# Rescheduling of the x loads in phase A and phase B0, and of the DVE norm work in phase B0

A Trainium2 kernel in raw Bass, reviewed for correctness before it was run.

## The reference

~~~python
import numpy as np
import jax
import jax.numpy as jnp
def _softmax(x, axis=-1):
    return jax.nn.softmax(x, axis=axis)
def _gelu(x):
    return jax.nn.gelu(x, approximate=True)
def _silu(x):
    return jax.nn.silu(x)
def _sigmoid(x):
    return jax.nn.sigmoid(x)
def _layernorm(x, axis=-1, eps=1e-05):
    m = jnp.mean(x, axis=axis, keepdims=True)
    v = jnp.var(x, axis=axis, keepdims=True)
    return (x - m) / jnp.sqrt(v + eps)
def _scatter_add(tgt, idx, src, axis=0):
    return tgt.at[idx].add(src)
def _segment_sum(src, seg, n):
    return jax.ops.segment_sum(src, seg, n)
kernel_name = 'mk_conv_seq_d1_conv_nhwc192_r2_188ace'
def setup_inputs(seed: int=0):
    np.random.seed(seed)
    _w = jnp.asarray
    def _rec_inputs():
        import jax
        import jax.numpy as jnp
        _gk = jax.random.key(seed)
        x = -0.0002221 + 1 * jax.random.normal(jax.random.fold_in(_gk, 1), (8, 64, 64, 96), jnp.float32)
        return x
    x = _rec_inputs()
    def _L0_conv_setup():
        import jax, jax.numpy as jnp
        import numpy as np
        B, HH, WW, E = (8, 64, 64, 96)
        NH = 8
        D1 = 3 * E // NH * NH
        HD = D1 // NH
        RPE = 256
        LAYERS = 3
        EPS = 1e-08
        def srms(x):
            d = x.shape[-1]
            norm = jnp.linalg.norm(x, axis=-1, keepdims=True)
            return x / (norm * d ** (-0.5) + EPS)
        def rpe_net(idx, pos_w, pos_b, lw, lb, out_w, out_b):
            h = idx @ pos_w.T + pos_b
            for i in range(LAYERS):
                h = jax.nn.relu(srms(h)) @ lw[i].T + lb[i]
            h = jax.nn.relu(srms(h)) @ out_w.T + out_b
            return h.reshape(idx.shape[0], NH, HD).transpose(1, 0, 2)
        def tno(v, axis, pos_w, pos_b, lw, lb, out_w, out_b):
            n = v.shape[axis]
            z = jnp.zeros((1,), jnp.float32)
            p = jnp.arange(1, n, dtype=jnp.float32)
            idx = jnp.concatenate([z, p, z, -p[::-1]]).reshape(-1, 1)
            a = rpe_net(idx, pos_w, pos_b, lw, lb, out_w, out_b)
            ak = a[:, None, :, :] if axis == -2 else a[:, :, None, :]
            y = jnp.fft.rfft(v, 2 * n, axis=axis)
            af = jnp.fft.rfft(ak, 2 * n, axis=axis)
            out = jnp.fft.irfft(af * y, 2 * n, axis=axis)
            return out[..., :n, :] if axis == -2 else out[..., :n, :, :]
        key = jax.random.key(seed)
        ks = jax.random.split(key, 19)
        s = 0.02
        rn = lambda k, shape, sc=s: jax.random.normal(k, shape, dtype=jnp.float32) * sc
        inp = {'x': jax.random.normal(ks[0], (B, HH, WW, E), dtype=jnp.float32), 'u_w': rn(ks[1], (D1, E)), 'u_b': rn(ks[2], (D1,)), 'v_w': rn(ks[3], (D1, E)), 'v_b': rn(ks[4], (D1,)), 'o_w': rn(ks[5], (E, D1)), 'o_b': rn(ks[6], (E,))}
        for i, name in enumerate(['rpe1', 'rpe2']):
            off = 7 + i * 6
            inp[name + '_pos_w'] = rn(ks[off], (RPE, 1), 0.5)
            inp[name + '_pos_b'] = rn(ks[off + 1], (RPE,), 0.5)
            inp[name + '_lw'] = rn(ks[off + 2], (LAYERS, RPE, RPE))
            inp[name + '_lb'] = rn(ks[off + 3], (LAYERS, RPE))
            inp[name + '_out_w'] = rn(ks[off + 4], (NH * HD, RPE))
            inp[name + '_out_b'] = rn(ks[off + 5], (NH * HD,))
        inp['H'] = HH
        inp['W'] = WW
        return inp
    _L0_conv_all = _L0_conv_setup()
    _L0_conv_in = {k: v for k, v in _L0_conv_all.items() if k in ('u_w', 'u_b', 'v_w', 'v_b', 'o_w', 'o_b', 'rpe1_pos_w', 'rpe1_pos_b', 'rpe1_lw', 'rpe1_lb', 'rpe1_out_w', 'rpe1_out_b', 'rpe2_pos_w', 'rpe2_pos_b', 'rpe2_lw', 'rpe2_lb', 'rpe2_out_w', 'rpe2_out_b')}
    del _L0_conv_all
    return {'x': x, 'L0_conv_u_w': _L0_conv_in['u_w'], 'L0_conv_u_b': _L0_conv_in['u_b'], 'L0_conv_v_w': _L0_conv_in['v_w'], 'L0_conv_v_b': _L0_conv_in['v_b'], 'L0_conv_o_w': _L0_conv_in['o_w'], 'L0_conv_o_b': _L0_conv_in['o_b'], 'L0_conv_rpe1_pos_w': _L0_conv_in['rpe1_pos_w'], 'L0_conv_rpe1_pos_b': _L0_conv_in['rpe1_pos_b'], 'L0_conv_rpe1_lw': _L0_conv_in['rpe1_lw'], 'L0_conv_rpe1_lb': _L0_conv_in['rpe1_lb'], 'L0_conv_rpe1_out_w': _L0_conv_in['rpe1_out_w'], 'L0_conv_rpe1_out_b': _L0_conv_in['rpe1_out_b'], 'L0_conv_rpe2_pos_w': _L0_conv_in['rpe2_pos_w'], 'L0_conv_rpe2_pos_b': _L0_conv_in['rpe2_pos_b'], 'L0_conv_rpe2_lw': _L0_conv_in['rpe2_lw'], 'L0_conv_rpe2_lb': _L0_conv_in['rpe2_lb'], 'L0_conv_rpe2_out_w': _L0_conv_in['rpe2_out_w'], 'L0_conv_rpe2_out_b': _L0_conv_in['rpe2_out_b']}
def reference(x, L0_conv_u_w, L0_conv_u_b, L0_conv_v_w, L0_conv_v_b, L0_conv_o_w, L0_conv_o_b, L0_conv_rpe1_pos_w, L0_conv_rpe1_pos_b, L0_conv_rpe1_lw, L0_conv_rpe1_lb, L0_conv_rpe1_out_w, L0_conv_rpe1_out_b, L0_conv_rpe2_pos_w, L0_conv_rpe2_pos_b, L0_conv_rpe2_lw, L0_conv_rpe2_lb, L0_conv_rpe2_out_w, L0_conv_rpe2_out_b):
    import jax
    import jax.numpy as jnp
    def _L0_conv_ref(x, u_w, u_b, v_w, v_b, o_w, o_b, rpe1_pos_w, rpe1_pos_b, rpe1_lw, rpe1_lb, rpe1_out_w, rpe1_out_b, rpe2_pos_w, rpe2_pos_b, rpe2_lw, rpe2_lb, rpe2_out_w, rpe2_out_b, H, W):
        import jax, jax.numpy as jnp
        import numpy as np
        B, HH, WW, E = (8, 64, 64, 96)
        NH = 8
        D1 = 3 * E // NH * NH
        HD = D1 // NH
        RPE = 256
        LAYERS = 3
        EPS = 1e-08
        def srms(x):
            d = x.shape[-1]
            norm = jnp.linalg.norm(x, axis=-1, keepdims=True)
            return x / (norm * d ** (-0.5) + EPS)
        def rpe_net(idx, pos_w, pos_b, lw, lb, out_w, out_b):
            h = idx @ pos_w.T + pos_b
            for i in range(LAYERS):
                h = jax.nn.relu(srms(h)) @ lw[i].T + lb[i]
            h = jax.nn.relu(srms(h)) @ out_w.T + out_b
            return h.reshape(idx.shape[0], NH, HD).transpose(1, 0, 2)
        def tno(v, axis, pos_w, pos_b, lw, lb, out_w, out_b):
            n = v.shape[axis]
            z = jnp.zeros((1,), jnp.float32)
            p = jnp.arange(1, n, dtype=jnp.float32)
            idx = jnp.concatenate([z, p, z, -p[::-1]]).reshape(-1, 1)
            a = rpe_net(idx, pos_w, pos_b, lw, lb, out_w, out_b)
            ak = a[:, None, :, :] if axis == -2 else a[:, :, None, :]
            y = jnp.fft.rfft(v, 2 * n, axis=axis)
            af = jnp.fft.rfft(ak, 2 * n, axis=axis)
            out = jnp.fft.irfft(af * y, 2 * n, axis=axis)
            return out[..., :n, :] if axis == -2 else out[..., :n, :, :]
        shortcut = x
        xn = srms(x)
        u = jax.nn.silu(xn @ u_w.T + u_b)
        v = jax.nn.silu(xn @ v_w.T + v_b)
        b = v.shape[0]
        v = v.reshape(b, H, W, NH, HD).transpose(0, 3, 1, 2, 4)
        out = tno(v, -3, rpe2_pos_w, rpe2_pos_b, rpe2_lw, rpe2_lb, rpe2_out_w, rpe2_out_b) + tno(v, -2, rpe1_pos_w, rpe1_pos_b, rpe1_lw, rpe1_lb, rpe1_out_w, rpe1_out_b)
        out = out.transpose(0, 2, 3, 1, 4).reshape(b, H, W, NH * HD)
        out = u * out
        return out @ o_w.T + o_b + shortcut
    def _gn(v, G=32, eps=1e-05):
        B_, H_, W_, C_ = v.shape
        g = v.reshape(B_, H_, W_, G, C_ // G)
        m = jnp.mean(g, axis=(1, 2, 4), keepdims=True)
        s = jnp.var(g, axis=(1, 2, 4), keepdims=True)
        return ((g - m) / jnp.sqrt(s + eps)).reshape(v.shape)
    def _ln_c(v, eps=1e-06):
        m = jnp.mean(v, axis=-1, keepdims=True)
        s = jnp.var(v, axis=-1, keepdims=True)
        return (v - m) / jnp.sqrt(s + eps)
    def _ln_t(v, eps=1e-05):
        m = jnp.mean(v, axis=-1, keepdims=True)
        s = jnp.var(v, axis=-1, keepdims=True)
        return (v - m) / jnp.sqrt(s + eps)
    def _to_tokens(v):
        B_, H_, W_, C_ = v.shape
        return v.reshape(B_, H_ * W_, C_)
    def _from_tokens(t, like):
        return t.reshape(like.shape)
    x = _L0_conv_ref(x, L0_conv_u_w, L0_conv_u_b, L0_conv_v_w, L0_conv_v_b, L0_conv_o_w, L0_conv_o_b, L0_conv_rpe1_pos_w, L0_conv_rpe1_pos_b, L0_conv_rpe1_lw, L0_conv_rpe1_lb, L0_conv_rpe1_out_w, L0_conv_rpe1_out_b, L0_conv_rpe2_pos_w, L0_conv_rpe2_pos_b, L0_conv_rpe2_lw, L0_conv_rpe2_lb, L0_conv_rpe2_out_w, L0_conv_rpe2_out_b, 64, 64)
    return x
_drawn_inputs = setup_inputs
def setup_inputs(seed=0):
    import zlib
    import numpy as np
    out = dict(_drawn_inputs(seed))
    spreads = {}
    factors = {'L0_conv_u_w': 4.766,
     'L0_conv_u_b': 8.0,
     'L0_conv_v_w': 6.346,
     'L0_conv_v_b': 8.0,
     'L0_conv_o_w': 4.664,
     'L0_conv_o_b': 100.458,
     'L0_conv_rpe1_pos_w': 8.0,
     'L0_conv_rpe1_pos_b': 8.0,
     'L0_conv_rpe1_lw': 7.778,
     'L0_conv_rpe1_lb': 8.0,
     'L0_conv_rpe1_out_w': 6.69,
     'L0_conv_rpe1_out_b': 8.0,
     'L0_conv_rpe2_pos_w': 8.0,
     'L0_conv_rpe2_pos_b': 8.0,
     'L0_conv_rpe2_lw': 7.816,
     'L0_conv_rpe2_lb': 8.0,
     'L0_conv_rpe2_out_w': 6.11,
     'L0_conv_rpe2_out_b': 8.0}
    for name, (base, spread) in spreads.items():
        noise = np.random.default_rng([zlib.crc32(name.encode()), seed]).standard_normal(out[name].shape)
        drawn = base * np.exp(spread * noise) if base else spread * noise
        out[name] = jnp.asarray(drawn.astype(out[name].dtype))
    for name, factor in factors.items():
        out[name] = (out[name] * factor).astype(out[name].dtype)
    return out
~~~

## The kernel before

This version passed the check below.

Parts that the change does not touch are left out, as marked.

~~~python
import itertools
import concourse.bass as bass
from concourse import mybir
from contextlib import ExitStack
IMAGES, HEIGHT, WIDTH, E = 8, 64, 64, 96
D = 288
RPE, LAYERS = 256, 3
EPS = 1e-8
P = 128
H = P // 2
NB = 4
STEPS = HEIGHT // 2
HALVES = IMAGES // NB
ALL_STEPS = HALVES * STEPS
KE = E + 1
NCH = D // E
UNIT = 8
UNITS = D // UNIT
RC = RPE // P
TOK = NB * P
CH = 4
CHUNKS = STEPS // CH
PAIRS = 4
NORM_STEPS = 2
STAGES = 3
YSETS = 3
EARLY = 256
ROOT_GUESS = 0x1FBD1DF5
def tno_kernel(nc, x, x_eT, u_wT, u_b, v_wT, v_b, o_wT, o_b, pos_w, pos_b, lwT, lb, out_wT, out_b, out):
    f32, f32r, i32 = mybir.dt.float32, mybir.dt.float32r, mybir.dt.int32
    ALU, ACT, AX = mybir.AluOpType, mybir.ActivationFunctionType, mybir.AxisListType
    ctx = ExitStack()
    with ctx:
# ... lines 34 to 36 left out
        V_BYTES = STEPS * D * NB * 4
# ... lines 38 to 44 left out
        V = V_BYTES
        U_BYTES = D * NB * 4
# ... lines 47 to 49 left out
        XHL = [22528, 28160]
# ... lines 51 to 71 left out
        K = V + 53120
# ... lines 73 to 82 left out
        ps = ctx.enter_context(nc.psum_tensor("ps", [P, 8, 512], f32))
        X_BANK, O_BANK, Y_BANK = 6, 7, 4
        VT_BANK = 4
        SET_BANK = [0, 2, 6]
        u_dram = nc.dram_tensor("u_dram", (HALVES, STEPS, P, D * NB), f32, kind="Internal").ap()
        a_dram = nc.dram_tensor("a_dram", (2, UNITS, P, UNIT), f32, kind="Internal").ap()
        def sem(name):
            return ctx.enter_context(nc.semaphore(name))
# ... lines 91 to 93 left out
        pos_loaded, rpe_loaded = sem("pos_loaded"), sem("rpe_loaded")
        zeroed, consts_ready, positions = sem("zeroed"), sem("consts_ready"), sem("positions")
        dve_chain, norm_chain = sem("dve_chain"), sem("norm_chain")
        rpe_squared, rpe_summed, rpe_diag = sem("rpe_squared"), sem("rpe_summed"), sem("rpe_diag")
        rpe_spread, rpe_normed, rpe_layer = sem("rpe_spread"), sem("rpe_normed"), sem("rpe_layer")
        a_ready, a_stored = sem("a_ready"), sem("a_stored")
        xn_loaded, squared, norms_summed, norms_ready = (
            sem("xn_loaded"), sem("squared"), sem("norms_summed"), sem("norms_ready"))
        xa_loaded = [sem(f"xa_loaded{k}") for k in range(2)]
        x_scaled, x_transposed, xh_ready, xl_ready = (
            sem("x_scaled"), sem("x_transposed"), sem("xh_ready"), sem("xl_ready"))
        projected, silu_done = sem("projected"), sem("silu_done")
        rows_set, g_rows_set = sem("rows_set"), sem("g_rows_set")
        ua_stored = [sem(f"ua_stored{k}") for k in range(2)]
        ub_stored = sem("ub_stored")
        u_loaded = [sem(f"u_loaded{k}") for k in range(CH)]
        ug_part, ug_ready, y_transposed = sem("ug_part"), sem("ug_ready"), sem("y_transposed")
        gh_ready, gl_ready = sem("gh_ready"), sem("gl_ready")
        o_projected, o_ready = sem("o_projected"), sem("o_ready")
        xe_loaded = [[sem(f"xe_loaded{h}{k}") for k in range((2, CH)[h])] for h in range(2)]
        o_stored = [[sem(f"o_stored{h}{k}") for k in range((2, CH)[h])] for h in range(2)]
        stage_loaded = [sem(f"stage_loaded{k}") for k in range(STAGES)]
        toepA_ready, toepB_ready = sem("toepA_ready"), sem("toepB_ready")
        vt_transposed, vt_ready = sem("vt_transposed"), sem("vt_ready")
        a_done, rows_half, conv_done = sem("a_done"), sem("rows_half"), sem("conv_done")
        y_nat, y_cross = sem("y_nat"), sem("y_cross")
        def wait(engine, semaphore, count):
            if isinstance(count, int) and count <= 0:
                return
            engine.wait_ge(semaphore, count)
        def chunks(engine, body, alone=1, after=None, tail=2):
            for c in range(alone):
                body(c, c == 0, False)
            if after:
                after()
            with engine.Fori(alone, CHUNKS - tail) as c:
                body(c, False, False)
            for c in range(CHUNKS - tail, CHUNKS):
                body(c, False, c == CHUNKS - 1)
        def conv_through(engine, half, unit):
            engine.wait_ge(y_nat, UNITS * half + unit + 1)
            engine.wait_ge(y_cross, 2 * (UNITS * half + unit + 1))
        block = ctx.enter_context(nc.Block())
        @block.sync
        def _(sp):
            def rows_of(half, step, steps, i):
                j, first = step // (STEPS // 2), STEPS * half + 2 * (step % (STEPS // 2))
                return x[first:first + 2 * steps].rearrange("s (q c) (j i e) -> j i c (s q) e", q=2, j=2, i=2)[j, i]
            def tokens_of(array, half, step):
                j, first = step // (STEPS // 2), STEPS * half + 2 * (step % (STEPS // 2))
                return array[first:first + 2].rearrange("s e (j m) -> j e s m", j=2)[j]
            def load_x_all(c):
                wait(sp, x_all_loaded, 32 * c)
                for i in range(2):
                    sp.dma_start(x_all[H * i:H * i + H, CH * c:CH * (c + 1)].rearrange("p s n e -> p (s n) e"),
                                 rows_of(0, CH * c, CH, i)).then_inc(x_all_loaded, 16)
            load_x_all(0)
            sp.dma_start(r_pw[:, 0], pos_w).then_inc(pos_loaded, 16)
            sp.dma_start(r_pw[:, 1], pos_b).then_inc(pos_loaded, 16)
            sp.dma_start(w_raw[0:E, 0], v_wT).then_inc(weights_loaded, 16)
            sp.dma_start(w_raw[E:KE, 0], v_b).then_inc(weights_loaded, 16)
            sp.dma_start(w_raw[0:E, 1], u_wT).then_inc(weights_loaded, 16)
            sp.dma_start(w_raw[E:KE, 1], u_b).then_inc(weights_loaded, 16)
            load_x_all(1)
            sp.dma_start(r_lb[:], lb).then_inc(rpe_loaded, 16)
            for n in range(2):
                sp.dma_start(r_lw[:, n], lwT[n].rearrange("l (c p) o -> p l c o", p=P)).then_inc(rpe_loaded, 16)
                sp.dma_start(r_ow[:, n], out_wT[n].rearrange("(c p) o -> p c o", p=P)).then_inc(rpe_loaded, 16)
                sp.dma_start(r_ob[0:1, n], out_b[n:n + 1, :]).then_inc(rpe_loaded, 16)
            for c in range(2, CHUNKS):
                load_x_all(c)
            sp.dma_start(wo_raw[0:E], o_wT.rearrange("(k c) e -> c k e", c=E)).then_inc(wo_loaded, 16)
            sp.dma_start(wo_raw[E:KE, 0], o_b).then_inc(wo_loaded, 16)
            def store_a():
                sp.wait_ge(a_ready, 2)
                for n in range(2):
                    sp.dma_start(a_dram[n].rearrange("u k c -> k u c"),
                                 r_a[:, n].rearrange("p (u c) -> p u c", c=UNIT)).then_inc(a_stored, 16)
            def load_norms(j):
                wait(sp, norms_summed, CHUNKS + j)
                for i in range(2):
                    sp.dma_start(x_n[H * i:H * i + H], rows_of(1, NORM_STEPS * j, NORM_STEPS, i)).then_inc(xn_loaded, 16)
            def load_xa(t, r):
                for i in range(2):
                    sp.dma_start(xa[r % 2][H * i:H * i + H], rows_of(1, t, 1, i)).then_inc(xa_loaded[r % 2], 16)
            def load_u(half, t, r):
                sp.dma_start(u_in[:, r % CH].rearrange("p n c -> p (n c)"),
                             u_dram[half, bass.ds(t, 1)].rearrange("s p m -> p (s m)")).then_inc(u_loaded[r % CH], 16)
            def store_u(half, t, source, stored):
                sp.wait_ge(silu_done, PAIRS * (STEPS * half + t) + PAIRS)
                sp.dma_start(u_dram[half, bass.ds(t, 1)].rearrange("s p m -> p (s m)"),
                             source.rearrange("p n c -> p (n c)")).then_inc(stored, 16)
            def load_xe(half, t, r):
                k = r % (2, CH)[half]
                sp.dma_start((x_e, x_e1)[half][:, k].rearrange("e (s m) -> e s m", s=2), tokens_of(x_eT, half, t)
                             ).then_inc(xe_loaded[half][k], 16)
            def store_out(half, t, r):
                k = r % (2, CH)[half]
                sp.wait_ge(o_ready, STEPS * half + t + 1)
                sp.dma_start(tokens_of(out, half, t), (x_e, x_e1)[half][:, k].rearrange("e (s m) -> e s m", s=2)
                             ).then_inc(o_stored[half][k], 16)
            def load_stage(half, n):
                k = n % STAGES
                if n >= STAGES:
                    sp.wait_ge(toepA_ready, UNITS * half + n - STAGES + 1)
                    sp.wait_ge(toepB_ready, UNITS * half + n - STAGES + 1)
                src = a_dram[0, n]
                runs = bass.AP(src.tensor, src.offset, [[UNIT, H], [UNITS * P * UNIT, 2], [1, H * UNIT]])
                for i in range(2):
                    sp.dma_start(stage[k][H * i:H * i + H].rearrange("p a k c -> p a (k c)"), runs
                                 ).then_inc(stage_loaded[k], 16)
            def after_networks():
                store_a()
                sp.wait_ge(a_stored, 32)
                load_stage(0, 0)
            def phase_a(c, first, last):
                for r in range(CH):
                    store_u(0, CH * c + r, u_in[:, r % 2], ua_stored[r % 2])
            for c in range(CHUNKS):
                if c == LAYERS + 1:
                    after_networks()
                phase_a(c, c == 0, c == CHUNKS - 1)
            def phase_c(half):
                extra = {}
                if half == 0:
                    sp.wait_ge(norms_summed, CHUNKS)
                    load_stage(0, 1)
                    load_stage(0, 2)
                    sp.wait_ge(wo_split, 4)
                    load_norms(0)
                    extra[12] = lambda: load_norms(1)
                    extra[24] = lambda: load_norms(2)
                else:
                    sp.wait_ge(y_transposed, NCH * STEPS)
                    load_stage(1, 2)
                    sp.wait_ge(o_projected, STEPS)
                    load_stage(1, 1)
                for n in range(STAGES, UNITS):
                    load_stage(half, n)
                    if n in extra:
                        extra[n]()
                    if n == 4:
                        for k in range(2):
                            if half == 0:
                                sp.wait_ge(ua_stored[k], 16 * (STEPS // 2))
                            else:
                                sp.wait_ge(ub_stored, 16 * STEPS)
                            load_u(half, k, k)
                    if n == 6:
                        if half:
                            for k in range(2):
                                sp.wait_ge(o_stored[0][k], 16 * (STEPS // 2))
                        else:
                            load_xa(0, 0)
                        for k in range((2, CH)[half]):
                            load_xe(half, k, k)
                sp.wait_ge(toepA_ready, UNITS * half + UNITS)
                sp.wait_ge(toepB_ready, UNITS * half + UNITS)
                load_u(half, 2, 2)
                load_u(half, 3, 3)
                if half == 0:
                    sp.wait_ge(conv_done, 2 * UNITS)
                    load_xa(1, 1)
            def phase_b0():
                def body(c, first, last):
                    for r in range(CH):
                        t = CH * c + r
                        if not (first and r == 0) and not (last and r > 0):
                            sp.wait_ge(y_transposed, NCH * t)
                            load_u(0, t + 3, r + 3)
                        if not (last and r >= CH - 2):
                            sp.wait_ge(x_transposed, STEPS + t + 1)
                            load_xa(t + 2, r)
                        if not first or r >= 2:
                            sp.wait_ge(o_stored[0][r % 2], 32 * c + 16 * (r // 2))
                            load_xe(0, t, r)
                        if not (first and r == 0):
                            store_out(0, t - 1, r + 1)
                        if r % 2 and not (isinstance(c, int) and 2 * c + r // 2 + 3 >= CHUNKS * 2):
                            load_norms(2 * c + (r // 2 + 3))
                        store_u(1, t, u_out, ub_stored)
                for c in range(CHUNKS):
                    body(c, c == 0, c == CHUNKS - 1)
                sp.wait_ge(y_transposed, NCH * (STEPS - 1))
                load_stage(1, 0)
                store_out(0, STEPS - 1, STEPS - 1)
            def phase_b1():
                def body(c, first, last):
                    for r in range(CH):
                        t = CH * c + r
                        if not (first and r == 0) and not (last and r > 0):
                            sp.wait_ge(y_transposed, NCH * STEPS + NCH * t)
                            load_u(1, t + 3, r + 3)
                        if not (first and r < CH - 1) and not (last and r == CH - 1):
                            up = (r + 1) // CH
                            sp.wait_ge(o_stored[1][(r + 1) % CH], 16 * c + 16 * up)
                            load_xe(1, t + 1, r + 1)
                        if not first or r >= 2:
                            store_out(1, t - 2, r + 2)
                for c in range(CHUNKS):
                    body(c, c == 0, c == CHUNKS - 1)
                for t in range(STEPS - 2, STEPS):
                    store_out(1, t, t)
            phase_c(0)
            phase_b0()
            phase_c(1)
            phase_b1()
            for k in range(2):
                sp.wait_ge(o_stored[0][k], 16 * (STEPS // 2))
            for k in range(CH):
                sp.wait_ge(o_stored[1][k], 16 * (STEPS // CH))
        @block.gpsimd
        def _(pool):
            nc.gpsimd.memset(ident[:], 0.0).then_inc(zeroed, 1)
            nc.gpsimd.memset(r_ones[:], 1.0).then_inc(zeroed, 1)
            pool.wait_ge(zeroed, 2)
            nc.gpsimd.affine_select(out=ident[:], in_=ident[:], compare_op=ALU.not_equal, fill=1.0, base=0,
                                    pattern=[[-1, P]], channel_multiplier=1).then_inc(consts_ready, 1)
            nc.gpsimd.iota(r_posi[:], pattern=[[-1, P]], base=WIDTH - 1, channel_multiplier=0).then_inc(positions, 1)
            pool.wait_ge(positions, 1)
            nc.gpsimd.tensor_copy(r_pos[:], r_posi[:]).then_inc(positions, 1)
            def scale(xs, source, r):
                factor = rn[:, bass.ds(xs * NB, NB)].unsqueeze(2).to_broadcast([P, NB, E])
                nc.gpsimd.tensor_tensor(out=xa[r % 2][:], in0=source, in1=factor, op=ALU.mult).then_inc(x_scaled, 1)
            def scale_a0(t, c, r):
                pool.wait_ge(norms_ready, c + 1)
                wait(pool, x_transposed, t - 1)
                scale(t, x_all[:, bass.ds(t, 1)].rearrange("p s n e -> p (s n) e"), r)
            def scale_a1(t, loads, pair, r):
                pool.wait_ge(norms_ready, CHUNKS + pair + 1)
                pool.wait_ge(xa_loaded[r % 2], 32 * loads)
                scale(STEPS + t, xa[r % 2][:], r)
            def square(source, target):
                nc.gpsimd.tensor_tensor(out=target, in0=source, in1=source, op=ALU.mult).then_inc(squared, 1)
            def square_a0(c, r):
                if r == 0:
                    pool.wait_ge(x_all_loaded, 32 * (c + 1))
                    wait(pool, norms_summed, c)
                square(x_all[:, bass.ds(CH * c + r, 1)].rearrange("p s n e -> p (s n) e"),
                       x_sq[:, NB * r:NB * (r + 1)])
            def square_a1(j):
                pool.wait_ge(xn_loaded, 32 * (j + 1))
                square(x_n[:], x_n[:])
            for r in range(2):
                square_a0(0, r)
            for r in range(CH - 2):
                square_a0(1, r)
            def phase_a(c, first, last):
                for r in range(CH):
                    scale_a0(CH * c + r, c, r)
                    if first and r == 0:
# ... lines 345 to 348 left out
                        square_a0(1, CH - 1)
                    if not (isinstance(c, int) and c >= CHUNKS - 2):
                        for k in ((), (0,), (1,), (2, 3))[r]:
                            square_a0(c + 2, k)
# ... lines 353 to 356 left out
            def gate(half, t, r, loads, start=0, end=D):
                pool.wait_ge(u_loaded[r % CH], 16 * CHUNKS * half + 16 * loads)
                tile = u_in[:, r % CH, :, start:end]
                return nc.gpsimd.tensor_tensor(
# ... lines 361 to 369 left out
            def body0(c, first, last):
                for r in range(CH):
                    t = CH * c + r
                    if not (last and r == CH - 1):
                        gate(0, t + 1, r + 1, c + 1 + (r + 1) // CH).then_inc(ug_ready, 1)
                    if not (last and r >= CH - 2):
                        scale_a1(t + 2, 2 * c + (r // 2 + 2), 2 * c + (r // 2 + 1), r)
                    if r % 2 and not (isinstance(c, int) and 2 * c + r // 2 + 3 >= 2 * CHUNKS):
                        square_a1(2 * c + (r // 2 + 3))
            chunks(pool, body0)
            open_b(1)
            def body1(c, first, last):
                for r in range(CH):
                    if not (last and r == CH - 1):
                        gate(1, CH * c + (r + 1), r + 1, c + 1 + (r + 1) // CH).then_inc(ug_ready, 1)
            chunks(pool, body1)
        @block.scalar
        def _(act):
            def high_x(xs, r, bank=X_BANK):
                act.wait_ge(x_transposed, xs + 1)
                wait(act, projected, PAIRS * (xs - 1))
                nc.scalar.copy(xh[r % 2][0:E], ps[0:E, bank]).then_inc(xh_ready, 1)
# ... lines 392 to 407 left out
            def phase_a(c, first, last):
                for r in range(CH):
                    t = CH * c + r
                    if not (last and r == CH - 1):
                        high_x(t + 1, r + 1)
                    for pair in range(2):
# ... lines 414 to 417 left out
            def phase_c(half):
                def evacuate_vt(n):
                    N = UNITS * half + n
# ... lines 421 to 436 left out
            def body0(c, first, last):
                for r in range(CH):
                    t = CH * c + r
                    start = first and r == 0
                    if not start and not (last and r == CH - 1):
                        high_x(STEPS + t + 1, r + 1)
                    banks = [Y_BANK + (NCH * r + k) % 2 for k in range(NCH)]
                    if start:
                        for pair in range(2):
                            silu_v(1, t, pair)
                    for k in range(2):
                        high_g(t, k, banks[k], g, t)
                    if not start:
                        for pair in range(2):
                            silu_v(1, t, pair)
                    high_g(t, 2, banks[2], g, t)
                    for pair in range(2):
                        silu_u(1, t, pair, u_out, ub_stored, 16 * t)
# ... lines 455 to 466 left out
        def _(dve):
# ... lines 468 to 495 left out
            def norms(first_step, steps, batch, layer=None):
# ... lines 497 to 503 left out
                def piece(k):
                    if k == 0:
                        dve.wait_ge(norms_summed, batch + 1)
                        if layer is not None:
                            dve.wait_ge(rpe_summed, layer + 1)
                            nc.vector.tensor_scalar(total[:, cols:wide], ps[:, 7, 0:2 * P:P], 1.0 / RPE, None, ALU.mult)
                    else:
                        dve.wait_ge(norm_chain, links * batch + k)
                    small[k]().then_inc(norm_chain if k < links else norms_ready, 1)
                    if k == links and layer is not None:
                        link(nc.vector.reciprocal(inv[:, cols:wide], root[:, cols:wide]))
                        for n in range(2):
# ... lines 516 to 523 left out
            def sum_a1(j):
                sum_squares(NORM_STEPS, x_n[:], CHUNKS + j, CH * CHUNKS + j + 1)
            def norms_a0(c, layer=None):
                return norms(CH * c, CH, c, layer)
            def norms_a1(j):
                return norms(STEPS + NORM_STEPS * j, NORM_STEPS, CHUNKS + j)
            def run(pieces):
                for piece in pieces:
                    piece()
# ... lines 533 to 559 left out
            sum_a0(0)
            run(norms_a0(0))
            rpe_square()
            dve.wait_ge(weights_loaded, 4 * 16)
# ... lines 564 to 569 left out
            def phase_a(c, first, last):
                networks = isinstance(c, int) and c <= LAYERS
                for r in range(CH):
                    if not (last and r == CH - 1):
                        low_x(CH * c + (r + 1), r + 1)
                    if r == 0 and not last:
                        pieces = norms_a0(c + 1, c if networks else None)
                    if r < 2 and not last:
                        half_way = len(pieces) // 2
                        run(pieces[half_way * r:half_way * (r + 1)])
                    if networks and r == 2:
                        rpe_norm(c)
                    if networks and r == 3:
                        rpe_finish(c)
                    if r == 3 and not (isinstance(c, int) and c >= CHUNKS - 2):
                        sum_a0(c + 2)
            sum_a0(1)
            chunks(dve, phase_a, LAYERS + 1)
            dve.wait_ge(wo_loaded, 2 * 16)
            for n, (w, raw) in enumerate(((wo[0:E], wo_raw[0:E]), (wo[E:KE, :, 0:1], wo_raw[E:KE, 0:1]))):
                nc.vector.tensor_copy(w[:, 0], raw).then_inc(wo_split, 1)
                dve.wait_ge(wo_split, 2 * n + 1)
                nc.vector.tensor_tensor(out=w[:, 1], in0=raw, in1=w[:, 0].bitcast(f32), op=ALU.subtract).then_inc(wo_split, 1)
            def phase_c(half):
                def toeplitz(axis, n):
                    N = UNITS * half + n
                    dve.wait_ge(stage_loaded[n % STAGES], 32 * ((UNITS // STAGES) * half + n // STAGES + 1))
                    target = (toepA, toepB)[axis][n % 2]
                    nc.vector.tensor_copy(target[:], stage[n % STAGES][:, axis].rearrange("p k c -> p c k")[:, :, ::-1]
                                          ).then_inc((toepA_ready, toepB_ready)[axis], 1)
                def evacuate_crossed(n):
                    for k in range(2):
                        to, of = slice(H * k, H * k + H), slice(H - H * k, P - H * k)
                        nc.vector.tensor_copy(
                            v[to, :, UNIT * n + NB:UNIT * n + UNIT],
                            ps[of, SET_BANK[n % YSETS] + 1].rearrange("p (c m) -> p m c", m=P)
                        ).then_inc(y_cross, 1)
                toeplitz(0, 0)
                if half:
                    add_x(0, STEPS - 1, STEPS - 1, 16 * (STEPS // 2))
                dve.wait_ge(projected, PAIRS * STEPS * (half + 1))
                toeplitz(1, 0)
                toeplitz(0, 1)
                dve.wait_ge(x_transposed, STEPS * (half + 1))
                if half:
                    dve.wait_ge(ub_stored, 16 * STEPS)
                toeplitz(1, 1)
                for n in range(UNITS):
                    if n + 2 < UNITS:
                        dve.wait_ge(a_done, 2 * (UNITS * half + n + 1))
                        toeplitz(0, n + 2)
                    dve.wait_ge(conv_done, 2 * (UNITS * half + n + 1))
                    evacuate_crossed(n)
                    if n + 2 < UNITS:
                        toeplitz(1, n + 2)
                    if half == 0 and n in (6, 16):
                        sum_a1((n - 6) // 10)
                        run(norms_a1((n - 6) // 10))
                    if half == 0 and n == UNITS - 2:
                        low_x(STEPS, 0, VT_BANK)
            def set_rows(half, tiles):
                dve.wait_ge(conv_done, 2 * UNITS * (half + 1))
                for tile in tiles:
                    for k, value in enumerate((1.0, 0.0)):
                        nc.vector.memset(tile[E:KE, k, 0].bitcast(f32), value).then_inc(g_rows_set, 1)
            def low_g(m, k, bank, tile):
                dve.wait_ge(gh_ready, NCH * m + (k + 1))
                nc.vector.tensor_tensor(out=tile[0:E, 1, k], in0=ps[0:E, bank], in1=tile[0:E, 0, k].bitcast(f32),
                                        op=ALU.subtract).then_inc(gl_ready, 1)
            def add_x(half, t, r, loads):
                k = r % (2, CH)[half]
                tile = (x_e, x_e1)[half][:, k]
                dve.wait_ge(xe_loaded[half][k], loads)
                dve.wait_ge(o_projected, STEPS * half + t + 1)
                bank = O_BANK if half == 0 else 6 + r % 2
                nc.vector.tensor_tensor(out=tile, in0=ps[0:E, bank], in1=tile, op=ALU.add).then_inc(o_ready, 1)
            def body0(c, first, last):
                for r in range(CH):
                    t = CH * c + r
                    start = first and r == 0
                    if not start and not (last and r == CH - 1):
                        low_x(STEPS + t + 1, r + 1)
                    banks = [Y_BANK + (NCH * r + k) % 2 for k in range(NCH)]
                    between = iter(())
                    if r % 2 == 0 and not last:
                        j = 2 * c + (r // 2 + 2)
                        sum_a1(j)
                        between = iter(norms_a1(j))
                    low_g(t, 0, banks[0], g)
                    run(itertools.islice(between, 2))
                    low_g(t, 1, banks[1], g)
                    if not start:
                        add_x(0, t - 1, r + 1, 32 * c + 16 * ((r - 1) // 2) + 16)
                    run(itertools.islice(between, 6))
                    low_g(t, 2, banks[2], g)
                    run(between)
                    if start:
                        low_x(STEPS + 1, 1)
            def body1(c, first, last):
                for r in range(CH):
                    t = CH * c + r
                    if not first or r >= 2:
                        add_x(1, t - 2, r + 2, 16 * c + (16 if r >= 2 else 0))
                    for k in range(NCH):
                        low_g(STEPS + t, k, NCH * (r % 2) + k, g1[r % 2])
            phase_c(0)
            set_rows(0, [g])
            for tile, value in ((xh[1], 1.0), (xl[1], 0.0)):
                nc.vector.memset(tile[E:KE].bitcast(f32), value).then_inc(rows_set, 1)
            chunks(dve, body0)
            phase_c(1)
            set_rows(1, g1)
            chunks(dve, body1)
            for t in range(STEPS - 2, STEPS):
                add_x(1, t, t, 16 * CHUNKS)
        @block.tensor
        def _(pe):
            def rpe_part(layer, r):
                if r == 0:
                    if layer == 0:
                        pe.wait_ge(rpe_loaded, 7 * 16)
                        pe.wait_ge(zeroed, 2)
                    pe.wait_ge(rpe_squared, layer + 1)
                    for n in range(2):
                        for c in range(RC):
                            last = nc.tensor.matmul(ps[:, 7, n * P:(n + 1) * P], r_sq[:, n, c], r_ones[:],
                                                    start=(c == 0), stop=(c == RC - 1))
                    last.then_inc(rpe_summed, 1)
                elif r == 2:
                    pe.wait_ge(rpe_diag, 2 * (layer + 1))
                    for n in range(2):
                        last = nc.tensor.matmul(ps[:, 4, n * P:(n + 1) * P], r_ones[:], r_diag[:, n],
                                                start=True, stop=True)
                    last.then_inc(rpe_spread, 1)
                elif r == 3:
                    pe.wait_ge(rpe_normed, RC * (layer + 1))
                    for n in range(2):
                        if layer < LAYERS:
                            for o in range(RC):
                                for c in range(RC):
                                    last = nc.tensor.matmul(ps[:, 5, (RC * n + o) * P:(RC * n + o + 1) * P],
                                                            r_lw[:, n, layer, c, o * P:(o + 1) * P], r_in[:, n, c],
                                                            start=(c == 0), stop=(c == RC - 1))
                        else:
                            for c in range(RC):
                                nc.tensor.matmul(ps[:, 4 + n, 0:D], r_in[:, n, c], r_ow[:, n, c],
                                                 start=(c == 0), stop=False)
                            last = nc.tensor.matmul(ps[:, 4 + n, 0:D], r_ones[0:1], r_ob[0:1, n], start=False, stop=True)
                    last.then_inc(rpe_layer, 1)
            SPLIT = ((0, 0), (1, 0), (0, 1))
            def transpose_x(xs, r, bank=X_BANK):
                pe.wait_ge(x_scaled, xs + 1)
                wait(pe, xl_ready, xs)
                for n in range(NB):
                    last = nc.tensor.transpose(ps[0:E, bank, n * P:(n + 1) * P], xa[r % 2][:, n], ident[:])
                last.then_inc(x_transposed, 1)
            def project(xs, r, pair):
                pe.wait_ge(xl_ready, xs + 1)
                wait(pe, silu_done, PAIRS * xs + (pair - 1))
                w = (wv, wu)[pair // 2]
                for n in range(2 * (pair % 2), 2 * (pair % 2) + 2):
                    for k, (xp, wp) in enumerate(SPLIT):
                        last = nc.tensor.matmul(ps[:, n, 0:D], (xh, xl)[xp][r % 2][:, n * P:(n + 1) * P],
# ... lines 733 to 757 left out
            def phase_a(c, first, last):
                for r in range(CH):
                    t = CH * c + r
                    if not (last and r == CH - 1):
                        transpose_x(t + 1, r + 1)
                    if isinstance(c, int) and c <= LAYERS:
                        rpe_part(c, r)
                    for pair in range(PAIRS):
                        project(t, r, pair)
            chunks(pe, phase_a, LAYERS + 1)
            def phase_c(half):
                def transpose_v(n):
                    N = UNITS * half + n
# ... lines 771 to 777 left out
                def along_columns(n):
                    N = UNITS * half + n
# ... lines 780 to 791 left out
                def along_rows(n, part):
                    N = UNITS * half + n
# ... lines 794 to 827 left out
            def body0(c, first, last):
                for r in range(CH):
                    t = CH * c + r
                    xs = STEPS + t
                    start = first and r == 0
                    banks = [Y_BANK + (NCH * r + k) % 2 for k in range(NCH)]
                    if start:
                        conv_through(pe, 0, UNITS - 2)
                        for pair in range(2):
                            project(xs, r, pair)
                        conv_through(pe, 0, UNITS - 1)
                    elif not (last and r == CH - 1):
                        transpose_x(xs + 1, r + 1)
                    for k in range(2):
                        transpose_g(0, t, r, k, banks[k], 0 if start else NCH * t + (k - 1))
                    if not start:
                        if first and r == 1:
                            pe.wait_ge(rows_set, 6)
                        for pair in range(2):
                            project(xs, r, pair)
                    transpose_g(0, t, r, 2, banks[2], NCH * t + 1)
                    project(xs, r, 2)
                    if start:
# ... lines 851 to 856 left out
            def body1(c, first, last):
                for r in range(CH):
# ... lines 859 to 863 left out
                    if first and r == 1:
                        pe.wait_ge(g_rows_set, 6)
                    if not (first and r == 0):
                        project_out(STEPS + t - 1, g1[(r + 1) % 2], 6 + (r + 1) % 2, 0 if first and r < 3 else STEPS + t - 2)
            phase_c(0)
# ... lines 869 to 872 left out
def kernel(**inputs):
# ... lines 874 to 893 left out
    for name, a in arrays.items():
        a = _np.ascontiguousarray(a)
        ins[f"in_{name}"] = a
        args.append(nc.dram_tensor(f"in_{name}", a.shape, _mybir.dt.from_np(a.dtype), kind="ExternalInput").ap())
    args.append(nc.dram_tensor("out_0", (ALL_STEPS, E, TOK), _mybir.dt.float32, kind="ExternalOutput").ap())
# ... lines 899 to 903 left out
~~~

## The change

The change spreads the up-front `x_all` loads over phase A, so that early stores and weight loads do not queue behind all eight chunks. In phase B0 it moves the second half's `xa` prefetch to a later transpose count and one step further ahead, so SP asks for step `t + 3` once step `t + 1` has been transposed. It also issues the norm loads on even steps. On the Vector engine, the first two `low_g` calls and `add_x` now come before the sum of squares and the norm pieces, which shortens the path to the output projection.

~~~diff
--- before.py
+++ after.py
@@ -159,10 +159,9 @@
             for n in range(2):
                 sp.dma_start(r_lw[:, n], lwT[n].rearrange("l (c p) o -> p l c o", p=P)).then_inc(rpe_loaded, 16)
                 sp.dma_start(r_ow[:, n], out_wT[n].rearrange("(c p) o -> p c o", p=P)).then_inc(rpe_loaded, 16)
                 sp.dma_start(r_ob[0:1, n], out_b[n:n + 1, :]).then_inc(rpe_loaded, 16)
-            for c in range(2, CHUNKS):
-                load_x_all(c)
+            load_x_all(2)
             sp.dma_start(wo_raw[0:E], o_wT.rearrange("(k c) e -> c k e", c=E)).then_inc(wo_loaded, 16)
             sp.dma_start(wo_raw[E:KE, 0], o_b).then_inc(wo_loaded, 16)
             def store_a():
                 sp.wait_ge(a_ready, 2)
@@ -206,8 +205,10 @@
                 store_a()
                 sp.wait_ge(a_stored, 32)
                 load_stage(0, 0)
             def phase_a(c, first, last):
+                if c + 3 < CHUNKS:
+                    load_x_all(c + 3)
                 for r in range(CH):
                     store_u(0, CH * c + r, u_in[:, r % 2], ua_stored[r % 2])
             for c in range(CHUNKS):
                 if c == LAYERS + 1:
@@ -260,17 +261,17 @@
                         t = CH * c + r
                         if not (first and r == 0) and not (last and r > 0):
                             sp.wait_ge(y_transposed, NCH * t)
                             load_u(0, t + 3, r + 3)
-                        if not (last and r >= CH - 2):
-                            sp.wait_ge(x_transposed, STEPS + t + 1)
-                            load_xa(t + 2, r)
+                        if t + 3 < STEPS:
+                            sp.wait_ge(x_transposed, STEPS + t + 2)
+                            load_xa(t + 3, r + 1)
                         if not first or r >= 2:
                             sp.wait_ge(o_stored[0][r % 2], 32 * c + 16 * (r // 2))
                             load_xe(0, t, r)
                         if not (first and r == 0):
                             store_out(0, t - 1, r + 1)
-                        if r % 2 and not (isinstance(c, int) and 2 * c + r // 2 + 3 >= CHUNKS * 2):
+                        if r % 2 == 0 and 2 * c + r // 2 + 3 < CHUNKS * 2:
                             load_norms(2 * c + (r // 2 + 3))
                         store_u(1, t, u_out, ub_stored)
                 for c in range(CHUNKS):
                     body(c, c == 0, c == CHUNKS - 1)
@@ -650,18 +651,17 @@
                     if not start and not (last and r == CH - 1):
                         low_x(STEPS + t + 1, r + 1)
                     banks = [Y_BANK + (NCH * r + k) % 2 for k in range(NCH)]
                     between = iter(())
+                    low_g(t, 0, banks[0], g)
+                    low_g(t, 1, banks[1], g)
+                    if not start:
+                        add_x(0, t - 1, r + 1, 32 * c + 16 * ((r - 1) // 2) + 16)
                     if r % 2 == 0 and not last:
                         j = 2 * c + (r // 2 + 2)
                         sum_a1(j)
                         between = iter(norms_a1(j))
-                    low_g(t, 0, banks[0], g)
-                    run(itertools.islice(between, 2))
-                    low_g(t, 1, banks[1], g)
-                    if not start:
-                        add_x(0, t - 1, r + 1, 32 * c + 16 * ((r - 1) // 2) + 16)
-                    run(itertools.islice(between, 6))
+                    run(itertools.islice(between, 4))
                     low_g(t, 2, banks[2], g)
                     run(between)
                     if start:
                         low_x(STEPS + 1, 1)
~~~

## The check

The check is the build for the chip, then a run in the instruction-level simulator with its race detector on. The run must end, and the outputs must be finite and agree with the reference within bounds. The ways it can end:

A. it passes
B. a data race: two accesses to the same memory (SBUF, PSUM or DRAM) that nothing orders, a PSUM bank conflict among them
C. a semaphore race: a wait that different increments can meet, or an increment or clear that is not ordered with a wait and can change what the wait sees
D. deadlock or hang: instructions wait on each other for ever, whether the build finds the cycle, the simulator stops, or the run times out
E. NaN or inf turns up in an output or on the way
F. wrong values: finite, but they differ from the reference by more than the check allows
G. a read of memory that was never written or still holds another tile's data, or an access out of bounds
H. the build refuses the kernel: no space, an operand or instruction that the hardware rules do not allow, or a check of the builder such as low-precision accumulation
I. the chip stops the program with an error

## The review, before the run

The riskiest part is the `xa` double buffer in phase B0, because both the wait and the index move.

**xa loads.** Before, SP at step t waited for `x_transposed >= STEPS + t + 1` and issued `load_xa(t + 2, r)`. `phase_c(0)` supplied steps 0 and 1 with `load_xa(0, 0)` and `load_xa(1, 1)`, so the loop supplied 2 to 31.

Now the loop has `sp.wait_ge(x_transposed, STEPS + t + 2)` and `load_xa(t + 3, r + 1)`, guarded by `t + 3 < STEPS`. It supplies 3 to 31. `phase_c` is unchanged and still supplies 0 and 1. The SP block is shown in full, and the hunk offsets leave no room for another edit, so nothing loads step 2.

Counts on `xa_loaded[0]`, with 32 per load:
- Step 0 brings it to 32.
- The next load into `xa[0]` is step 4, issued at SP t=1.
- Pool in `body0`, c=0, r=0 calls `scale_a1(2, 2, 1, 0)`, whose `pool.wait_ge(xa_loaded[r % 2], 32 * loads)` asks for 64.

Trace:
- SP t=0 waits for `x_transposed >= 34`. Step 1 is already loaded and its transpose does not need step 2, so SP proceeds and loads step 3 into `xa[1]`.
- SP t=1 waits for `x_transposed >= 35`, which means step 2 has been transposed.
- PE at t=1 calls `transpose_x(xs + 1, r + 1)`, which waits for `x_scaled >= STEPS + 3`. That is Pool's scale of step 2.
- Pool waits for `xa_loaded[0] >= 64` with the count at 32. Only SP can raise it, by loading step 4 after the wait at 35.

This is a cycle SP → PE → Pool → SP, with no other producer for any of the three semaphores. Step 4 cannot slip into step 2's place and give wrong values, because its own load is behind the wait. If SP got past that point, Pool would take step 4 as step 2, but it cannot get there.

**xa overwrite.** Step t+3 goes into `xa[(t+1) % 2]` after step t+1 has been transposed. The slot is free, so there is no race.

**x_all loads.** Chunks 0 to 2 are up front, and `phase_a(c)` loads c+3 for c = 0 to 4, so every chunk is loaded once. Pool in phase_a(c) squares chunk c+2, which SP loaded at the start of its phase_a(c-1), after stores of chunk c-2 at most. Chunk 7 comes after `after_networks()`, which depends on the networks ending in chunk 3. That work needs squares only up to chunk 5, loaded in SP's phase_a(2). No cycle arises here. The wait `32 * c` still separates successive chunks on the one semaphore.

**x_all memory.** These bytes were free from the start in the passing version. The later load still completes before `square_a0` and `scale_a0` read them. The reuse of the space is ordered by the same consumers as before.

**wo_raw.** It now loads earlier, but the dropped waits covered only `x_all` transfers and no engine access.

**load_norms.** Even steps t = 0, 2, … give j = 3, 4, …, 15, so all are still covered. `wait(sp, norms_summed, CHUNKS + j)` keeps the load behind the sum of j-1. At t=0 that sum is `sum_a1(2)` on DVE, which does not depend on SP's later work.

**DVE order.** `low_g` waits for `gh_ready`, and `add_x` waits for `xe_loaded` and `o_projected`. None of these needs the norms of the same step. All norm pieces still run: four, then the rest through `run(between)`.

**Shapes, dtypes, numerics.** No operand, bank or arithmetic changes, and `c` is a Python int in the SP loops, so the new comparisons build.

The place that deserves the least trust is the `xa` prefetch in `phase_b0` against its two-step prologue in `phase_c`. The hang skill page ("Debugging Trainium Hangs") lists an unsatisfiable set of semaphore waits among the usual causes of a kernel hang, and this is one.

Chances: A 2%, B 2%, C 1%, D 92%, E 0.5%, F 1%, G 1%, H 0.25%, I 0.25%.

Forecast: D.

## The result

The version deadlocked.

~~~text
DeadlockException: Deadlock detected!
simulate(): machine quiescent with 10 timeline(s) still parked — deadlock:
  core 0 I-1287: parked on SemWait { wait: SyncWait { sync_type: semaphore, id: 124, ant_name: Some("xa_loaded0"), wait_mode: sem_ge_imm, wait_value: Some(64), wait_reg: None }, receive_overhead_ns: 35 }
  core 0 I-1289: parked on DeviceAcquire { device: Engine { engine: Pool, component: WAIT_STAGE }, role: OTHER, parts: DeviceParts { mask: 65535, mode: 0 } }
  core 0 I-1291: parked on DeviceAcquire { device: Engine { engine: Pool, component: WAIT_STAGE }, role: OTHER, parts: DeviceParts { mask: 65535, mode: 0 } }
  core 0 I-2092: parked on SemWait { wait: SyncWait { sync_type: semaphore, id: 127, ant_name: Some("x_transposed"), wait_mode: sem_ge_imm, wait_value: Some(35), wait_reg: None }, receive_overhead_ns: 4 }
  core 0 I-3803: parked on SemWait { wait: SyncWait { sync_type: semaphore, id: 128, ant_name: Some("xh_ready"), wait_mode: sem_ge_imm, wait_value: Some(35), wait_reg: None }, receive_overhead_ns: 7 }
  core 0 I-3805: parked on DeviceAcquire { device: Engine { engine: DVE, component: WAIT_STAGE }, role: OTHER, parts: DeviceParts { mask: 65535, mode: 0 } }
  core 0 I-3807: parked on DeviceAcquire { device: Engine { engine: DVE, component: WAIT_STAGE }, role: OTHER, parts: DeviceParts { mask: 65535, mode: 0 } }
  core 0 I-3809: parked on DeviceAcquire { device: Engine { engine: DVE, component: WAIT_STAGE }, role: OTHER, parts: DeviceParts { mask: 65535, mode: 0 } }
  core 0 I-381: parked on SemWait { wait: SyncWait { sync_type: semaphore, id: 127, ant_name: Some("x_transposed"), wait_mode: sem_ge_imm, wait_value: Some(35), wait_reg: None }, receive_overhead_ns: 0 }
  core 0 I-7716: parked on SemWait { wait: SyncWait { sync_type: semaphore, id: 126, ant_name: Some("x_scaled"), wait_mode: sem_ge_imm, wait_value: Some(35), wait_reg: None }, receive_overhead_ns: 12 }
  Core 0: PE waits for PL, PL waits for SP, SP waits for PE.
  The program has branches, so an instruction said to be still to come may never run.
  Core 0: PE is stuck at I-7716 (EventSemaphore, just before kernel.py:724): x_scaled (Sem126) is 34 and must be >= 35. PL I-1287 (TensorTensor, kernel.py:318) would add 1, but PL is stuck at it; 13 more instructions would add to it.
  Core 0: PL is stuck at I-1287 (TensorTensor, kernel.py:318): xa_loaded0 (Sem124) is 32 and must be >= 64. SP I-381 (DMACopy, kernel.py:177) would add 16, but SP is stuck at it; 27 more instructions would add to it.
[cut]
~~~

## The repair

A later version passed the same check. Against the failing version:

~~~diff
--- before.py
+++ after.py
@@ -250,18 +250,20 @@
                             load_xe(half, k, k)
                 sp.wait_ge(toepA_ready, UNITS * half + UNITS)
                 sp.wait_ge(toepB_ready, UNITS * half + UNITS)
                 load_u(half, 2, 2)
                 load_u(half, 3, 3)
                 if half == 0:
                     sp.wait_ge(conv_done, 2 * UNITS)
                     load_xa(1, 1)
             def phase_b0():
+                sp.wait_ge(x_transposed, STEPS + 1)
+                load_xa(2, 2)
                 def body(c, first, last):
                     for r in range(CH):
                         t = CH * c + r
                         if not (first and r == 0) and not (last and r > 0):
                             sp.wait_ge(y_transposed, NCH * t)
                             load_u(0, t + 3, r + 3)
                         if t + 3 < STEPS:
                             sp.wait_ge(x_transposed, STEPS + t + 2)
                             load_xa(t + 3, r + 1)
~~~

## Why

The fault is in `phase_b0` on SP. The two changed lines that matter are `sp.wait_ge(x_transposed, STEPS + t + 2)` and `load_xa(t + 3, r + 1)`.

Before, trip t waited for `STEPS + t + 1` and loaded step t + 2. In both versions the loop therefore loads step s after a wait for `STEPS + s - 1`. Each trip now handles the next step, and the old first trip has gone: wait for 33, load step 2.

`phase_c(0)` still supplies only `load_xa(0, 0)` and `load_xa(1, 1)`. The loop now supplies 3 to 31, so no line loads step 2.

Positions in code order:
- **SP:** trip t = 0 waits for 34 and loads step 3 into `xa[1]`. Trip t = 1 waits for 32 + 1 + 2 = 35 and would then load step 4 into `xa[0]`. It stops at that wait, before the load. The tool shows I-381, a DMACopy at kernel.py:177, parked on `x_transposed` at 35.
- **Pool:** in `body0` with c = 0, r = 0 it reaches `scale_a1(2, 2, 1, 0)`. That asks `xa_loaded[0]` for 32 * 2 = 64. Only step 0 has been loaded there, so the count is 32. This is the only trip that asks for 64 on that semaphore, and I-1287 shows that wait.
- **PE:** at t = 1, `transpose_x(xs + 1, r + 1)` has xs + 1 = 34 and waits for `x_scaled` at 35. The tool reads 34. The transpose that would raise `x_transposed` to 35 comes after this wait.

So PE waits for Pool's scale of step 2, Pool waits for a load into `xa[0]`, and SP's next such load waits for PE's transpose of step 2. The tool says the same: "PE waits for PL, PL waits for SP, SP waits for PE."

Its counts fit as well. Loads of steps 4, 6, …, 30 into `xa[0]` are 14 steps of two DMAs, or 28. That is I-381 plus the "27 more instructions".

The other parked timelines fit as followers. One waits for `x_transposed` at 35, which matches `high_x` of the same step. Another waits for `xh_ready` at 35, and three more queue behind it in the DVE wait stage. The last two are parked at Pool's wait stage, behind I-1287.

The repair adds `sp.wait_ge(x_transposed, STEPS + 1)` and `load_xa(2, 2)` ahead of the loop. The index 2 % 2 selects `xa[0]` and `xa_loaded[0]`. The wait for 33 means step 0 has been transposed out of that buffer, which is the pairing of the old first trip.

`xa_loaded[0]` now receives 16 loads, or 512. Pool's last even step, 30, asks for 32 * 16 = 512. Without step 2 the total could never pass 480. This is a cure: the missing data is loaded, under the right guard.

The load is what was missing, the wait guards the buffer that it overwrites, and the repair holds nothing else. No run shows the load without the wait. The changes to `x_all`, to the norm loads and to the DVE order are unchanged in the version that passed, so they are not the cause. The part of the report that was cut is not needed for the cycle. Whether the new schedule saves time is not settled by these runs.

## On a chip

It would hang on a chip too: the three waits are ordinary semaphore waits in the program, and no increment outside the cycle can meet them. The Trainium skill page "Debugging Trainium Hangs" names an unsatisfiable set of semaphore waits as a cause of kernel hangs and describes the execute timeout that follows. A chip run is not shown (not run).

## The review in hindsight

The review was right, and it predicted the numbers in the report: 35 for SP, 64 against 32 for Pool, and `STEPS + 3` for PE.

The deciding step was to list which steps each version loads, prologue included: "It supplies 3 to 31. `phase_c` is unchanged and still supplies 0 and 1." The gap at step 2 follows at once.

It then asked whether the next load into the same buffer, step 4, could satisfy Pool's count and turn the hang into wrong values. It closed that with step 4's own wait at 35.

One small weakness is the paragraph on `x_all` memory, which closes the point by comparison with the earlier version and quotes no line. The later version keeps those loads and passed, so the conclusion stands.

## What to carry to other kernels

When a change deepens a prefetch loop by one, list the items that the prologue and the loop load together. The prologue has to grow by the item that the loop no longer loads.

Then compare the total increments per buffer with the consumer's last wait: here 480 against 512 shows the shortage before any run.

If an item is missing, check whether the next load into the same buffer waits on that item's consumer. If it does, and that consumer waits for a count that no other load can raise, the result is a cycle of waits, not stale data.
